# A change to a kernel

A Trainium2 kernel in raw Bass. Each change is traced through the code before it is run; then its result is given, and at the end why.

## The inputs

From the reference program:

~~~python
kernel_name = 'mk_perceiver_d1_seqx_r4_1c950a'
~~~

The reference program's inputs, by name, type and shape:

~~~text
x: float32 [64, 64, 256]
ctx_1024: float32 [64, 256, 256]
L0_xattn_Wq: float32 [256, 256]
L0_xattn_bq: float32 [256]
L0_xattn_Wkv: float32 [512, 256]
L0_xattn_bkv: float32 [512]
L0_xattn_q_gamma: float32 [16]
L0_xattn_q_beta: float32 [16]
L0_xattn_k_gamma: float32 [16]
L0_xattn_k_beta: float32 [16]
L0_xattn_Wproj: float32 [256, 256]
L0_xattn_bproj: float32 [256]
L0_attn_Wq: float32 [256, 256]
L0_attn_bq: float32 [256]
L0_attn_Wk: float32 [256, 256]
L0_attn_bk: float32 [256]
L0_attn_Wv: float32 [256, 256]
L0_attn_bv: float32 [256]
L0_attn_Wo: float32 [256, 256]
L0_attn_bo: float32 [256]
L0_attn_J_attn: float32 [16, 16, 16]
L0_attn_lambda_attn: float32 []
L0_ffn_router_w: float32 [256, 16]
L0_ffn_gate_w: float32 [16, 256, 128]
L0_ffn_up_w: float32 [16, 256, 128]
L0_ffn_down_w: float32 [16, 128, 256]
L0_ffn_shared_gate_w: float32 [256, 256]
L0_ffn_shared_up_w: float32 [256, 256]
L0_ffn_shared_down_w: float32 [256, 256]
~~~

## The kernel

This version passes the check below. Parts that the changes do not touch are left out, as marked.

~~~python
from contextlib import ExitStack
import numpy as np
import concourse.bass as bass
from concourse import mybir
ALU = mybir.AluOpType
ACT = mybir.ActivationFunctionType
AX = mybir.AxisListType
F32 = mybir.dt.float32
BF16 = mybir.dt.bfloat16
F32R = mybir.dt.float32r
I32 = mybir.dt.int32
U32 = mybir.dt.uint32
P = 128
DIM = 256
H, HD = 16, 16
B, N, M = 64, 64, 256
TOK = B * N
TILES = TOK // P
KD = DIM // P
HG = P // HD
G = H // HG
QG = 4
HP = H // 2
E, F = 16, 128
PAIRS = 2 * TOK
SLOTS = PAIRS // P + E
DEEP = 4
EPS = 1e-5
MASKED = -1e30
MAGIC = 1597463007.0
C_XT, C_Q = 1, 2
C_K, C_V = (0, 3), (4, 5)
C_USES, C_BANKS = 6, 2
A_QT, A_KT = 0, (1, 2)
A_MAX = 3
A_S = 11
A_OT = 19
A_USES, A_BANKS = 20, 2
B_XT, B_QK, B_V, B_QJ = 0, 1, 2, 3
B_S, B_PT, B_O = (4, 5), (6, 7), (8, 9)
B_WO, B_HT, B_GU, B_ST, B_Y = 10, 11, 12, 13, 14
B_USES, B_BANKS = 15, 3
class Event:
    def __init__(self, sem, k=1, per=1):
        self.sem, self.k, self.per = sem, k, per
    def of(self, tile):
        return tile * self.per + self.k
def freed(eng, event, tile, buffers=1):
    if not isinstance(tile, int) or tile >= buffers:
        eng.wait_ge(event.sem, tile * event.per + (event.k - buffers * event.per))
def ahead(eng, event, j, lag):
    if not isinstance(j, int) or j >= lag:
        eng.wait_ge(event.sem, event.of(j - lag))
def column(t, j):
    return t[:, j:j + 1] if isinstance(j, int) else t[:, bass.ds(j, 1)]
def row(t, j):
    return t[:, j, :] if isinstance(j, int) else t[:, bass.ds(j, 1), :].rearrange("p o m -> p (o m)")
def block_of(t, j):
    return t[j] if isinstance(j, int) else t[bass.ds(j, 1), :, :].rearrange("o p m -> p (o m)")
def perceiver_block(nc, w, out):
    x, ctxT = w["x"], w["ctxT"]
    with ExitStack() as ctx:
        def sb(name, shape, dt=F32):
            return ctx.enter_context(nc.sbuf_tensor(name, shape, dt))
        def sem(name):
            return ctx.enter_context(nc.semaphore(name))
# ... lines 67 to 70 left out
        wa = {n: sb("wa_" + n, [P, KD, DIM]) for n in "qkvo"}
        jmix = sb("jmix", [P, QG, P])
        w_route = sb("w_route", [P, KD, E])
        ws_gu = sb("ws_gu", [P, KD, 2 * DIM])
        ws_down = sb("ws_down", [P, KD, DIM])
        cols = sb("cols", [P, 15])
# ... lines 77 to 83 left out
        before = sb("before", [P, P])
# ... lines 85 to 125 left out
        x1T = sb("x1T", [P, KD, P])
# ... lines 127 to 178 left out
        rows_d = nc.dram_tensor("normalised_rows", (TOK, DIM), F32, kind="Internal").ap()
        base_d = nc.dram_tensor("rows_without_experts", (TOK, DIM), F32, kind="Internal").ap()
        y_d = nc.dram_tensor("expert_rows", (SLOTS * P, DIM), F32, kind="Internal").ap()
        ringC = ctx.enter_context(nc.psum_tensor("ringC", [P, C_BANKS, 512], F32))
        ringA = ctx.enter_context(nc.psum_tensor("ringA", [P, A_BANKS, 512], F32))
        oA = ctx.enter_context(nc.psum_tensor("oA", [P, 512], F32))
        ringB = ctx.enter_context(nc.psum_tensor("ringB", [P, B_BANKS, 512], F32))
        def bankA(u):
            return ringA[:, u % A_BANKS, :]
        def bankC(u):
            return ringC[:, u % C_BANKS, :]
        def bankB(u):
            return ringB[:, u % B_BANKS, :]
        def ring(name, banks, uses):
            full = [sem(f"full{name}{k}") for k in range(banks)]
            free = [sem(f"free{name}{k}") for k in range(banks)]
            return ([Event(full[u % banks], u // banks + 1, uses // banks) for u in range(uses)],
                    [Event(free[u % banks], u // banks + 1, uses // banks) for u in range(uses)])
        fullC, freeC = ring("C", C_BANKS, C_USES)
        fullA, freeA = ring("A", A_BANKS, A_USES)
        fullB, freeB = ring("B", B_BANKS, B_USES)
        def claim(pe, free, banks, u, tile):
            if u >= banks:
                pe.wait_ge(free[u - banks].sem, free[u - banks].of(tile))
            else:
                freed(pe, free[u + len(free) - banks], tile)
        def claimA(pe, u, tile):
            claim(pe, freeA, A_BANKS, u, tile)
        def claimC(pe, u, tile):
            claim(pe, freeC, C_BANKS, u, tile)
        def claimB(pe, u, tile):
            claim(pe, freeB, B_BANKS, u, tile)
        x1_ready, x2_ready, su_ready, qkT_ready = freeA[A_OT], freeB[B_WO], freeB[B_GU], freeB[B_QK]
# ... lines 212 to 229 left out
        def chain(name, *steps):
            one = sem(name)
            return {n: Event(one, k + 1, len(steps)) for k, n in enumerate(steps)}
# ... lines 233 to 253 left out
        def bank(k):
            return ringC[:, k, :] if k < 2 else ringA[:, k - 2, :] if k < 4 else oA[:, :] if k == 4 else ringB[:, k - 5, :]
        block = ctx.enter_context(nc.Block())
        def rounds(eng, count, body, drain=0):
            for c in range(DEEP):
                body(c, c, 0)
            with eng.Fori(1, count // DEEP) as n:
                for c in range(DEEP):
                    body(n * DEEP + c, c, n)
            for c in range(drain):
                body(count + c, c, count // DEEP)
        def tiles(eng, step):
            for e in range(5):
                step(*(e - lag if e >= lag else None for lag in range(5)), (e - 1) % 2)
            with eng.Fori(2, TILES // 2 - 1) as n:
                for odd in range(2):
                    step(*(n * 2 + (odd + 1 - lag) for lag in range(5)), odd)
            for e in range(TILES - 1, TILES + 4):
                step(*(e - lag if e - lag < TILES else None for lag in range(5)), (e - 1) % 2)
# ... lines 273 to 275 left out
        def _(sp):
            def load(dst, src, done=weights_in):
                sp.dma_start(dst, src).then_inc(done, 16)
            def halves(name):
                return w[name].rearrange("(k p) n -> p k n", p=P)
            def load_cross_weights():
                load(cols[:, :], w["cols"])
                load(rows[:, :, :], w["rows"].partition_broadcast(P))
                load(wx_kv_in, halves("wx_kv"))
                load(wx_q[:, :, :], halves("wx_q"))
                load(wx_o[:, :, :], w["wx_o"])
                load(wa["o"][:, :, :], halves("wa_o"))
                load(ident[:, :], w["ident"])
                load(headmask[:, :], w["headmask"])
            def load_self_weights():
                for dst, name in ((wa["q"], "wa_q"), (wa["k"], "wa_k"), (wa["v"], "wa_v"), (w_route, "w_route"),
                                  (ws_down, "ws_down")):
                    load(dst[:, :, :], halves(name), self_weights_in)
                load(ws_gu[:, :, 0:DIM], halves("ws_gate"), self_weights_in)
                load(ws_gu[:, :, DIM:2 * DIM], halves("ws_up"), self_weights_in)
                load(jmix[:, :, :], w["jmix"], self_weights_in)
                load(quadmask[:, :], w["quadmask"], self_weights_in)
                load(causal[:, :], w["causal"], self_weights_in)
            def load_expert_weights():
                load(before[:, :], w["before"], expert_weights_in)
                load(numbers[:, :], w["numbers"].partition_broadcast(P), expert_weights_in)
                load(lane_no[:, :], w["lane_no"], expert_weights_in)
                load(w_down[:, :, :], w["e_down"].rearrange("e f d -> f e d"), expert_weights_in)
                for k in range(KD):
                    for half, name in enumerate(("e_gate", "e_up")):
                        load(w_gu[:, k, :, half * F:(half + 1) * F], w[name][:, k * P:(k + 1) * P, :].rearrange("e p f -> p e f"),
                             expert_weights_in)
            def load_tile(c):
                freed(sp, ev["ct_rest_ready"], c)
                for k in range(KD):
                    here = ctx_d[c, k] if isinstance(c, int) else \
                        ctx_d[bass.ds(c, 1), k, :, :, :].rearrange("o p b m -> p (o b) m")
                    sp.dma_start(ct_in[:, k, :, :], here).then_inc(ctx_in[k], 16)
                freed(sp, ev["xn_ready"], c)
                freed(sp, ev["xres_ready"], c)
                sp.dma_start(xt[:, :], block_of(x_d, c)).then_inc(x_in, 16)
            def step(e, c, a, b, d, s):
                if e is not None:
                    load_tile(e)
                if isinstance(e, int) and e == 0:
                    load_self_weights()
                if isinstance(e, int) and e == 2:
                    load_expert_weights()
                if d is not None:
                    sp.wait_ge(ev["h_ready"].sem, ev["h_ready"].of(d))
                    sp.dma_start(block_of(rows_t, d), h[:, :]).then_inc(h_out, 16)
                    sp.wait_ge(freeB[B_Y].sem, freeB[B_Y].of(d))
                    sp.dma_start(block_of(base_t, d), base[:, :]).then_inc(base_out, 16)
            rows_t = rows_d.rearrange("(t p) d -> t p d", p=P)
# ... lines 330 to 334 left out
            def store_y(j, c, n):
                sp.wait_ge(ev["y_ready"].sem, ev["y_ready"].of(j))
                sp.dma_start(block_of(y_t, j), y[:, c, :]).then_inc(y_out[c], 16)
            rounds(sp, SLOTS, store_y)
            def store_out(t, c, n):
                ahead(sp, ev["half_summed"], t, DEEP)
                sp.dma_start(base4[:, c, :], block_of(base_t, t)).then_inc(base_in[c], 16)
                if not isinstance(t, int) or t >= 2:
                    store_last(t - 2, (c - 2) % DEEP, n)
            def store_last(t, c, n):
                sp.wait_ge(ev["res_ready"].sem, ev["res_ready"].of(t))
                sp.dma_start(block_of(out_t, t), res[:, c, :]).then_inc(out_done[c], 16)
# ... lines 347 to 353 left out
        def _(pe):
            pe.wait_ge(setup_dve, 1)
            for side, wo in ((0, wx_o), (1, wa["o"])):
                for k in range(2):
                    mm = pe.matmul(ringA[:, side, 0:DIM], bcol[:, 2 * side + k, :], wo[:, k, :], start=(k == 0), stop=(k == 1))
            mm.then_inc(setup_pe, 1)
            pe.wait_ge(weights_set, 1)
            def context_product(c, s, u, jj, part, halves=(0, 1)):
                if 0 in halves:
                    claimC(pe, u, c)
                if u == C_K[0] and 0 in halves:
                    pe.wait_ge(ev["ct_rest_ready"].sem, ev["ct_rest_ready"].of(c))
                for half in halves:
                    j = 2 * jj + half
                    for k in range(KD):
                        for n, (left, right) in enumerate(((ct, wx_kv), (ct, wx_kv_rest), (ct_rest, wx_kv))):
                            mm = pe.matmul(bankC(u)[:, half * DIM:(half + 1) * DIM],
                                           left[:, s, k, j // 2, (j % 2) * P:(j % 2 + 1) * P],
                                           right[:, k, part * DIM:(part + 1) * DIM],
                                           start=(k == 0 and n == 0), stop=(k == 1 and n == 2))
                if 1 in halves:
                    mm.then_inc(fullC[u].sem, 1)
            def turn(claim_, u, bank, full, src, tile):
                claim_(pe, u, tile)
                for k in range(KD):
                    mm = pe.transpose(bank(u)[:, k * P:(k + 1) * P], src[:, k * P:(k + 1) * P], ident[:, :])
                mm.then_inc(full[u].sem, 1)
            def project(claim_, u, bank, full, lhs, rhs, tile, n=DIM):
                claim_(pe, u, tile)
                for k in range(KD):
                    mm = pe.matmul(bank(u)[:, 0:n], lhs(k), rhs[:, k, 0:n], start=(k == 0), stop=(k == 1))
                mm.then_inc(full[u].sem, 1)
            def keys_turned(a, g):
                claimA(pe, A_KT[g], a)
                if g == 0:
                    pe.wait_ge(ev["kn23_ready"].sem, ev["kn23_ready"].of(a))
                for j in range(4):
                    mm = pe.transpose(bankA(A_KT[g])[:, j * P:(j + 1) * P], kn[:, j, g * P:(g + 1) * P], ident[:, :])
                mm.then_inc(fullA[A_KT[g]].sem, 1)
            def rough_scores(a, rounds_):
                for r in rounds_:
                    b, g, half = r // 4, r // 2 % 2, r % 2
                    u = A_MAX + r
                    claimA(pe, u, a)
                    if r == 0:
                        pe.wait_ge(freeA[A_KT[1]].sem, freeA[A_KT[1]].of(a))
                    if r in (0, 2):
                        pe.wait_ge(ev[f"qbdb{g}_ready"].sem, ev[f"qbdb{g}_ready"].of(a))
                    for c in range(2):
                        hh = 4 * half + 2 * c
                        mm = pe.matmul(bankA(u)[:, c * M:(c + 1) * M], qbdb[:, g, b, hh:hh + 2, :].rearrange("p a n -> p (a n)"),
                                       kTb[:, g, b * M:(b + 1) * M], start=True, stop=True)
                    mm.then_inc(fullA[u].sem, 1)
            def scores(a, r):
                b, g, mc = r // 4, r // 2 % 2, r % 2
                u = A_S + r
                claimA(pe, u, a)
                pe.matmul(bankA(u), kT[:, g, b * M + mc * P:b * M + (mc + 1) * P],
                          qbd[:, g, b, :, :].rearrange("p a n -> p (a n)"), start=True, stop=False)
                pe.wait_ge(ev[f"shift{b}_ready"].sem, ev[f"shift{b}_ready"].of(a))
                pe.matmul(bankA(u), negones[:, :], shift[:, b, 4 * g:4 * g + 4, :].rearrange("p a n -> p (a n)"),
                          start=False, stop=True).then_inc(fullA[u].sem, 1)
            def weighted(a, q):
                b, g = q // 2, q % 2
                pe.wait_ge(freeA[A_S + 2 * q + 1].sem, freeA[A_S + 2 * q + 1].of(a))
                if q == 0:
                    freed(pe, ev["on1_ready"], a)
                if q == 2:
                    pe.wait_ge(ev["on0_ready"].sem, ev["on0_ready"].of(a))
                for p4 in range(4):
                    hp = 4 * g + p4
                    for mc in range(2):
                        mm = pe.matmul(oA[:, hp * 34:hp * 34 + 33], pt[:, q % 2, mc, p4 * P:(p4 + 1) * P],
                                       va[:, 2 * b + mc, hp, 0:33], start=(mc == 0), stop=(mc == 1))
                mm.then_inc(ev[f"pv{q}"].sem, 1)
            def heads_turned(a):
                claimA(pe, A_OT, a)
                for b in range(2):
                    pe.wait_ge(ev[f"on{b}_ready"].sem, ev[f"on{b}_ready"].of(a))
                    mm = pe.transpose(bankA(A_OT)[:, b * P:(b + 1) * P], on[:, b, :, :].rearrange("p a d -> p (a d)"), ident[:, :])
                mm.then_inc(fullA[A_OT].sem, 1)
            def self_qk(b):
                if isinstance(b, int) and b == 0:
                    pe.wait_ge(self_weights_in, 16 * 10)
                claimB(pe, B_QK, b)
                pe.wait_ge(freeB[B_XT].sem, freeB[B_XT].of(b))
                for s, wt in enumerate((wa["q"], wa["k"])):
                    for g in range(G):
                        at = (s * G + g) * P
                        for k in range(KD):
                            mm = pe.matmul(bankB(B_QK)[:, at:at + P], wt[:, k, g * P:(g + 1) * P], x1T[:, k, :],
                                           start=(k == 0), stop=(k == 1))
                mm.then_inc(fullB[B_QK].sem, 1)
            def self_mix(b):
                if isinstance(b, int) and b == 0:
                    pe.wait_ge(self_weights_set, 1)
                claimB(pe, B_QJ, b)
                pe.wait_ge(ev["q4_ready"].sem, ev["q4_ready"].of(b))
                for q4 in range(QG):
                    mm = pe.matmul(bankB(B_QJ)[:, q4 * P:(q4 + 1) * P], jmix[:, q4, :], qk4[:, 0, q4, :], start=True, stop=True)
                mm.then_inc(fullB[B_QJ].sem, 1)
            def self_scores(b, g):
                claimB(pe, B_S[g], b)
                pe.wait_ge(bdt_ready.sem, bdt_ready.of(b))
                pe.wait_ge(qkT_ready.sem, qkT_ready.of(b))
                for p4 in range(4):
                    q4, j = 2 * g + p4 // 2, p4 % 2
                    for bb in range(2):
                        at = (p4 * 2 + bb) * N
                        mm = pe.matmul(bankB(B_S[g])[:, at:at + N],
                                       bd[:, q4, bb, 2 * j:2 * j + 2, :].rearrange("p a n -> p (a n)"),
                                       qk4[:, 1, q4, bb * N:(bb + 1) * N], start=True, stop=True)
                mm.then_inc(fullB[B_S[g]].sem, 1)
            def probs_turned(b, g):
                claimB(pe, B_PT[g], b)
                pe.wait_ge(ev["pn_ready"].sem, ev["pn_ready"].of(b))
                for p4 in range(4):
                    hp = 4 * g + p4
                    mm = pe.transpose(bankB(B_PT[g])[:, p4 * P:(p4 + 1) * P],
                                      pn[:, 2 * hp:2 * hp + 2, :].rearrange("p a n -> p (a n)"), ident[:, :])
                mm.then_inc(fullB[B_PT[g]].sem, 1)
            def self_weighted(b, bb):
                claimB(pe, B_O[bb], b)
                if bb == 0:
                    pe.wait_ge(freeB[B_V].sem, freeB[B_V].of(b))
                    pe.wait_ge(freeB[B_PT[1]].sem, freeB[B_PT[1]].of(b))
                pe.matmul(bankB(B_O[bb])[0:32, 0:HD], v2[:, 0, 0, :], v2[:, 0, 0, 0:HD], start=True, stop=True)
                lo = bb * N
                for g in range(G):
                    for odd in range(2):
                        for p4 in range(4):
                            hp = 4 * g + p4
                            mm = pe.matmul(bankB(B_O[bb])[32 * p4:32 * p4 + 32, g * N:(g + 1) * N],
                                           v2[lo:lo + N, hp, odd, :], pT[lo:lo + N, hp, odd * N:(odd + 1) * N],
                                           start=(odd == 0), stop=(odd == 1))
                mm.then_inc(fullB[B_O[bb]].sem, 1)
            def step(e, c, a, b, d, s):
                if c is not None:
                    context_product(c, s, C_K[0], 0, 0, (0,))
                if d is not None:
                    pe.wait_ge(su_ready.sem, su_ready.of(d))
                    turn(claimB, B_ST, bankB, fullB, su, d)
                if c is not None:
                    context_product(c, s, C_K[0], 0, 0, (1,))
                if d is not None:
                    pe.wait_ge(freeB[B_ST].sem, freeB[B_ST].of(d))
                    project(claimB, B_Y, bankB, fullB, lambda k: suT[:, k, :], ws_down, d)
                if b is not None:
                    pe.wait_ge(ev["x1n_ready"].sem, ev["x1n_ready"].of(b))
                    turn(claimB, B_XT, bankB, fullB, x1n, b)
                if a is not None:
                    rough_scores(a, (0, 1))
                if b is not None:
                    self_qk(b)
                if c is not None:
                    pe.wait_ge(ev["xn_ready"].sem, ev["xn_ready"].of(c))
                    turn(claimC, C_XT, bankC, fullC, xn, c)
                if a is not None:
                    rough_scores(a, (2, 3))
                if b is not None:
                    project(claimB, B_V, bankB, fullB, lambda k: x1T[:, k, :], wa["v"], b)
                if a is not None:
                    rough_scores(a, (4,))
                if c is not None:
                    pe.wait_ge(freeC[C_XT].sem, freeC[C_XT].of(c))
                    project(claimC, C_Q, bankC, fullC, lambda k: xnT[:, k, :], wx_q, c)
                if a is not None:
                    rough_scores(a, (5,))
                    rough_scores(a, (6, 7))
                if b is not None:
                    self_mix(b)
                if a is not None:
                    for r in range(4):
                        scores(a, r)
                    weighted(a, 0)
                if b is not None:
                    self_scores(b, 0)
                    self_scores(b, 1)
                if a is not None:
                    weighted(a, 1)
                    scores(a, 4)
                    scores(a, 5)
                if c is not None:
                    context_product(c, s, C_K[1], 1, 0)
                if a is not None:
                    weighted(a, 2)
                    scores(a, 6)
                    scores(a, 7)
# ... lines 542 to 553 left out
                if b is not None:
                    pe.wait_ge(o2T_ready.sem, o2T_ready.of(b))
                    project(claimB, B_WO, bankB, fullB, lambda k: o2T[:, k, :, :].rearrange("p a n -> p (a n)"), wa["o"], b)
                if c is not None:
                    context_product(c, s, C_V[1], 1, 1)
# ... lines 559 to 567 left out
                if b is not None:
                    pe.wait_ge(ev["h_ready"].sem, ev["h_ready"].of(b))
                    turn(claimB, B_HT, bankB, fullB, h, b)
                if c is not None:
                    keys_turned(c, 0)
                if b is not None:
                    pe.wait_ge(ev["hT_ready"].sem, ev["hT_ready"].of(b))
                    for k in range(KD):
                        mm = pe.matmul(bankB(B_HT)[:, DIM:DIM + E], hT[:, k, :], w_route[:, k, :], start=(k == 0), stop=(k == 1))
                    mm.then_inc(ev["route_full"].sem, 1)
                    project(claimB, B_GU, bankB, fullB, lambda k: hT[:, k, :], ws_gu, b, 2 * DIM)
                if c is not None:
                    keys_turned(c, 1)
# ... lines 581 to 590 left out
            def place(t, c, n):
                for k in range(2):
                    q = 2 * (c % 2) + k
                    if k == 0:
                        pe.wait_ge(ev["hot_ready"].sem, ev["hot_ready"].of(t))
                    mm = pe.matmul(bank(2)[:, 0:2 * SLOTS], at_slot[:, q, :], at_column[:, q, :], start=False, stop=False,
                                   skip_group_check=True)
                mm.then_inc(ev["hot_used"].sem, 1)
# ... lines 599 to 601 left out
            def expert(j, c, n):
                if not isinstance(j, int) or j < SLOTS:
                    pe.reg_load(lies_at[c], column(weights_at_i[0:1, :], j))
                def now(lag):
                    i = j - lag
                    return not isinstance(i, int) or 0 <= i < SLOTS, i, (c - lag) % DEEP
                go, i, s = now(0)
                if go:
# ... lines 610 to 615 left out
                if go:
                    col = pe.snap(lies_at[s], min_val=0, max_val=(E - 1) * DIM)
                    pe.wait_ge(ev["rowsT_ready"].sem, ev["rowsT_ready"].of(i))
                    ahead(pe, ev["esu_ready"], i, 2)
                    for k in range(KD):
                        mm = pe.matmul(bank(2 + s % 2)[:, 0:2 * F], xgT[:, s % 2, k * P:(k + 1) * P],
                                       w_gu[:, k, :, :].rearrange("p e f -> p (e f)")[:, bass.ds(col, 2 * F)],
# ... lines 623 to 641 left out
        def _(act):
            act.wait_ge(weights_set, 1)
            def values(c, jj):
                u = C_V[jj]
                act.wait_ge(fullC[u].sem, fullC[u].of(c))
                if jj == 0:
                    freed(act, ev["pv3"], c)
                act.activation(va[:, 2 * jj:2 * jj + 2, :, 0:32],
                               bankC(u).rearrange("p (j h d) -> p j h d", j=2, d=32), ACT.Copy).then_inc(freeC[u].sem, 1)
            def squares(c, jj):
                u = C_K[jj]
                act.wait_ge(freeC[u].sem, freeC[u].of(c))
                freed(act, ev[("k_sum01", "k_sum23")[jj]], c)
                act.activation(ksq[:, 2 * jj:2 * jj + 2, :], kc[:, 2 * jj:2 * jj + 2, :], ACT.Square)\
                    .then_inc(ev[("k_sq01", "k_sq23")[jj]].sem, 1)
            def exponential(a, r):
                act.wait_ge(fullA[A_S + r].sem, fullA[A_S + r].of(a))
                q = r // 2
                if r % 2 == 0:
                    if q >= 2:
                        act.wait_ge(ev[f"pv{q - 2}"].sem, ev[f"pv{q - 2}"].of(a))
                    else:
                        freed(act, ev[f"pv{q + 2}"], a)
                act.activation(pt[:, q % 2, r % 2, :], bankA(A_S + r), ACT.Exp).then_inc(freeA[A_S + r].sem, 1)
            def rows_of(dst, bank_, full, done, b):
                act.wait_ge(full.sem, full.of(b))
                act.copy(dst[:, :, :].rearrange("p k n -> p (k n)"), bank_[:, 0:DIM]).then_inc(done.sem, 1)
            def keys_in(c, g):
                act.wait_ge(fullA[A_KT[g]].sem, fullA[A_KT[g]].of(c))
                if g == 0:
                    freed(act, fullA[A_S + 7], c)
                act.activation(kT[:, g, :], bankA(A_KT[g]), ACT.Identity, bias=cols[:, 3:4], scale=cols[:, 2:3])
                act.activation(kTb[:, g, :], bankA(A_KT[g]), ACT.Identity, bias=cols[:, 3:4], scale=cols[:, 2:3])\
                    .then_inc(freeA[A_KT[g]].sem, 1)
            def queries_or_keys(b, side, done):
                act.wait_ge(fullB[B_QK].sem, fullB[B_QK].of(b))
                freed(act, fullB[B_S[1]], b)
                for q4 in range(QG):
                    g, lo = q4 // 2, q4 % 2 * (P // 2)
                    raw = bankB(B_QK)[lo:lo + P // 2, (side * G + g) * P:(side * G + g + 1) * P]
                    bias = cols[lo:lo + P // 2, 4 + 2 * side + g:5 + 2 * side + g]
                    quarter = cols[lo:lo + P // 2, 13 + g:14 + g]
                    act.activation(qk4[P // 2:P, side, q4, :], raw, ACT.Tanh, bias=bias)
                    ins = act.activation(qk4[0:P // 2, side, q4, :], raw, ACT.Identity,
                                         bias=bias if side else quarter, scale=1.0 if side else HD ** -0.5)
                ins.then_inc(done.sem, 1)
            def rough_queries(a, g):
                act.wait_ge(ev[f"qbd{g}_ready"].sem, ev[f"qbd{g}_ready"].of(a))
                act.copy(qbdb[:, g, :, :, :], qbd[:, g, :, :, :]).then_inc(ev[f"qbdb{g}_ready"].sem, 1)
            def step(e, c, a, b, d, s):
                if d is not None:
                    freed(act, fullB[B_Y], d)
                    rows_of(suT, bankB(B_ST), fullB[B_ST], freeB[B_ST], d)
                if b is not None:
                    freed(act, fullB[B_V], b)
                    rows_of(x1T, bankB(B_XT), fullB[B_XT], freeB[B_XT], b)
                if a is not None:
                    rough_queries(a, 1)
                if b is not None:
                    queries_or_keys(b, 0, ev["q4_ready"])
                if c is not None:
                    freed(act, fullC[C_Q], c)
                    rows_of(xnT, bankC(C_XT), fullC[C_XT], freeC[C_XT], c)
                if b is not None:
                    queries_or_keys(b, 1, qkT_ready)
                if c is not None:
                    squares(c, 0)
                if b is not None:
                    act.wait_ge(fullB[B_V].sem, fullB[B_V].of(b))
                    freed(act, fullB[B_O[1]], b)
                    vv = bankB(B_V)[:, 0:DIM].rearrange("p (h o d) -> p h o d", o=2, d=HD)
                    act.activation(v2[:, :, 0, 0:HD], vv[:, :, 0, :], ACT.Copy)
                    act.activation(v2[:, :, 1, HD:2 * HD], vv[:, :, 1, :], ACT.Copy).then_inc(freeB[B_V].sem, 1)
                if c is not None:
                    act.wait_ge(freeC[C_Q].sem, freeC[C_Q].of(c))
# ... lines 717 to 730 left out
                if b is not None:
                    for g in range(G):
                        act.wait_ge(fullB[B_PT[g]].sem, fullB[B_PT[g]].of(b))
                        if g == 0:
                            freed(act, fullB[B_O[1]], b)
                        act.copy(pT[:, 4 * g:4 * g + 4, :].rearrange("p a n -> p (a n)"), bankB(B_PT[g])).then_inc(freeB[B_PT[g]].sem, 1)
                if b is not None:
                    freed(act, fullB[B_WO], b)
                    for bb in range(2):
                        act.wait_ge(fullB[B_O[bb]].sem, fullB[B_O[bb]].of(b))
                        act.activation(o2T[:, :, bb, :], bankB(B_O[bb])[:, 0:P].rearrange("p (g n) -> p g n", g=G), ACT.Copy)\
                            .then_inc(freeB[B_O[bb]].sem, 1)
                if c is not None:
                    values(c, 0)
# ... lines 745 to 752 left out
                if c is not None:
                    act.wait_ge(fullA[A_QT].sem, fullA[A_QT].of(c))
                    freed(act, ev["qbd1_ready"], c)
                    act.activation(qT[:, :, :].rearrange("p k n -> p (k n)"), bankA(A_QT)[:, 0:DIM], ACT.Identity,
                                   bias=cols[:, 1:2], scale=cols[:, 0:1]).then_inc(freeA[A_QT].sem, 1)
                if b is not None:
                    freed(act, fullB[B_GU], b)
                    rows_of(hT, bankB(B_HT), fullB[B_HT], ev["hT_ready"], b)
                if c is not None:
                    keys_in(c, 0)
                if b is not None:
                    act.wait_ge(fullB[B_GU].sem, fullB[B_GU].of(b))
                    freed(act, ev["sg_ready"], b)
                    act.activation(th[:, :], bankB(B_GU)[:, 0:DIM], ACT.Tanh, scale=0.5).then_inc(ev["th_ready"].sem, 1)
                if c is not None:
                    keys_in(c, 1)
                    rough_queries(c, 0)
            tiles(act, step)
            act.wait_ge(routed, 2)
            act.activation(prob, tmp, ACT.Exp).then_inc(exps_ready, 1)
            act.wait_ge(ids_ready, 1)
            def expert(j, c, n):
                def now(lag):
                    i = j - lag
                    return not isinstance(i, int) or 0 <= i < SLOTS, i, (c - lag) % DEEP
                go, i, s = now(0)
                if go:
                    act.wait_ge(ev["rows_turned"].sem, ev["rows_turned"].of(i))
                    ahead(act, ev["gu_ready"], i, 2)
                    act.copy(xgT[:, s % 2, :], bank(s % 2)[:, 0:DIM]).then_inc(ev["rowsT_ready"].sem, 1)
                go, i, s = now(1)
                if go:
# ... lines 785 to 794 left out
        def _(pool):
# ... lines 796 to 843 left out
            def gather(j, c, n):
                if not (isinstance(n, int) and n == 0):
                    pool.wait_ge(rows_in[c], 16 * n)
                pool.tensor_copy(now_ids[:, c:c + 1], column(ids, j)).then_inc(ev["ids_copied"].sem, 1)
                pool.wait_ge(ev["ids_copied"].sem, ev["ids_copied"].of(j))
                ahead(pool, ev["rows_turned"], j, DEEP)
                pool.tensor_tensor(idle[:, :], lane_no[:, :], lane_no[:, :], ALU.add)
                pool.indirect_dma_start(out=xg[:, c, :], out_offset=None, in_=rows_d[:, :],
                                        in_offset=bass.IndirectOffsetOnAxis(ap=now_ids[:, c:c + 1], axis=0)).then_inc(rows_in[c], 16)
# ... lines 853 to 870 left out
        def _(dve):
# ... lines 872 to 876 left out
            dve.wait_ge(weights_in, 16 * 8)
            dve.tensor_copy(bcol, cols[:, 9:13].unsqueeze(2).to_broadcast([P, 4, P])).then_inc(setup_dve, 1)
            dve.tensor_reduce(wmean[:, :, 0:H], wx_q[:, :, :].rearrange("p k (h d) -> p k h d", d=HD), AX.X, ALU.add)
            dve.tensor_reduce(wmean[:, :, H:2 * H], wx_kv_in[:, :, 0:DIM].rearrange("p k (h d) -> p k h d", d=HD), AX.X, ALU.add)
# ... lines 881 to 893 left out
            dve.tensor_tensor(wx_kv_rest[:, :, :], wx_kv_in, wx_kv[:, :, :].bitcast(F32), ALU.subtract)
            dve.tensor_scalar(cols[:, 0:2], cols[:, 0:2], HD ** -0.5, None, ALU.mult)
            dve.tensor_scalar(cols[:, 13:15], cols[:, 4:6], HD ** -0.5, None, ALU.mult)
            dve.wait_ge(setup_pe, 1)
            dve.tensor_tensor(rows[:, 2:4, :], ringA[:, 0:2, 0:DIM], rows[:, 2:4, :], ALU.add).then_inc(weights_set, 1)
            dve.wait_ge(weights_set, 1)
            def normalise(t, ln, src, dst, pre, done):
                dve.bn_stats(ln[:, 0:6], src[:, :]).then_inc(ev[pre + "_stats"].sem, 1)
                dve.wait_ge(ev[pre + "_stats"].sem, ev[pre + "_stats"].of(t))
                dve.memset(ln[:, 15:16], 0.0)
                dve.bn_aggr(ln[:, 6:8], ln[:, 0:6]).then_inc(ev[pre + "_meanvar"].sem, 1)
                dve.wait_ge(ev[pre + "_meanvar"].sem, ev[pre + "_meanvar"].of(t))
                dve.tensor_scalar(ln[:, 8:9], ln[:, 7:8], EPS, None, ALU.add).then_inc(ev[pre + "_veps"].sem, 1)
            def normalised(t, ln, src, dst, pre, done):
                dve.wait_ge(ev[pre + "_rstd"].sem, ev[pre + "_rstd"].of(t))
                dve.tensor_scalar(dst[:, :], src[:, :], ln[:, 6:7], ln[:, 9:10], ALU.subtract, ALU.mult).then_inc(ev[done].sem, 1)
            def keys(a, jj):
                u = C_K[jj]
                dve.wait_ge(fullC[u].sem, fullC[u].of(a))
                if jj == 0:
                    freed(dve, ev["kn23_ready"], a)
                dve.tensor_tensor(kc[:, 2 * jj:2 * jj + 2, :], bankC(u).rearrange("p (j n) -> p j n", j=2),
                                  rows[:, 1, :].unsqueeze(1).to_broadcast([P, 2, DIM]), ALU.add).then_inc(freeC[u].sem, 1)
            def sums(a, jj):
                dve.wait_ge(ev[("k_sq01", "k_sq23")[jj]].sem, ev[("k_sq01", "k_sq23")[jj]].of(a))
                dve.tensor_reduce(ss[:, H * (1 + 2 * jj):H * (3 + 2 * jj)],
                                  ksq[:, 2 * jj:2 * jj + 2, :].rearrange("p j (h d) -> p (j h) d", d=HD), AX.X, ALU.add)\
                    .then_inc(ev[("k_sum01", "k_sum23")[jj]].sem, 1)
# ... lines 922 to 940 left out
            def blocks(dst, src, mask):
                shape = [P, 2, mask.shape[1], N]
                return dict(out=dst, in0=src.unsqueeze(2).to_broadcast(shape),
                            in1=mask[:, :].unsqueeze(1).unsqueeze(3).to_broadcast(shape), op=ALU.mult)
            def query_blocks(c, g):
                dve.tensor_tensor(**blocks(qbd[:, g, :, :, :], qT[:, g, :].rearrange("p (b n) -> p b n", b=2), headmask))\
                    .then_inc(ev[f"qbd{g}_ready"].sem, 1)
            def maxima(a, rounds_):
                for r in rounds_:
                    bb, u = r // 4, A_MAX + r
                    dve.wait_ge(fullA[u].sem, fullA[u].of(a))
                    if r % 4 == 0:
                        freed(dve, ev[f"shift{bb}_ready"], a)
                    dve.tensor_reduce(mx[:, bb, 2 * (r % 4):2 * (r % 4) + 2], bankA(u).rearrange("p (c m) -> p c m", c=2),
                                      AX.X, ALU.max).then_inc(freeA[u].sem, 1)
            def heads_out(a, bb):
                oo = oA[:, 0:HP * 34].rearrange("p (a e) -> p a e", e=34)
                dve.wait_ge(ev[f"pv{2 * bb + 1}"].sem, ev[f"pv{2 * bb + 1}"].of(a))
                dve.reciprocal(rz[:, bb, :], oo[:, :, 32]).then_inc(ev[f"rz{bb}"].sem, 1)
                dve.wait_ge(ev[f"rz{bb}"].sem, ev[f"rz{bb}"].of(a))
                freed(dve, fullA[A_OT], a)
                for odd in range(2):
                    lo = odd * N
                    dve.tensor_tensor(on[lo:lo + N, bb, :, :], oo[lo:lo + N, :, odd * HD:(odd + 1) * HD],
                                      rz[lo:lo + N, bb, :].unsqueeze(2).to_broadcast([N, HP, HD]), ALU.mult)\
                        .then_inc(ev[(f"onlo{bb}", f"on{bb}_ready")[odd]].sem, 1)
            def step(e, c, a, b, d, s):
                if d is not None:
                    dve.wait_ge(fullB[B_Y].sem, fullB[B_Y].of(d))
                    if not isinstance(d, int) or d > 0:
                        dve.wait_ge(base_out, 16 * d)
                    dve.tensor_tensor(base[:, :], bankB(B_Y)[:, 0:DIM], x2[:, :], ALU.add).then_inc(freeB[B_Y].sem, 1)
                if c is not None:
                    dve.wait_ge(x_in, c * 16 + 16)
                    normalise(c, lnA, xt, xn, "a", "xn_ready")
                    keys(c, 0)
                    freed(dve, fullC[C_XT], c)
                    normalised(c, lnA, xt, xn, "a", "xn_ready")
                if a is not None:
                    maxima(a, (0, 1))
                    maxima(a, (2, 3, 4))
                if c is not None:
                    dve.wait_ge(fullC[C_Q].sem, fullC[C_Q].of(c))
                    dve.tensor_tensor(qc[:, :], bankC(C_Q)[:, 0:DIM], rows[:, 0, :], ALU.add).then_inc(freeC[C_Q].sem, 1)
                if a is not None:
                    maxima(a, (5, 6, 7))
                if b is not None:
                    if isinstance(b, int) and b == 0:
                        dve.wait_ge(self_weights_in, 16 * 10)
                        dve.tensor_scalar(jmix[P // 2:P, :, :], jmix[P // 2:P, :, :], cols[P // 2:P, 8:9], None, ALU.mult)
                        dve.tensor_scalar(ws_down[:, :, :], ws_down[:, :, :], 0.5, None, ALU.mult).then_inc(self_weights_set, 1)
                    dve.wait_ge(fullB[B_QJ].sem, fullB[B_QJ].of(b))
                    freed(dve, fullB[B_S[1]], b)
                    for q4 in range(QG):
                        ins = dve.tensor_tensor(**blocks(bd[:, q4, :, :, :], bankB(B_QJ)[:, q4 * P:(q4 + 1) * P]
                                                         .rearrange("p (b n) -> p b n", b=2), quadmask))
                    ins.then_inc(bdt_ready.sem, 1)
                if e is not None:
                    for k in range(KD):
                        dve.wait_ge(ctx_in[k], e * 16 + 16)
                    freed(dve, fullC[C_V[1]], e, buffers=2)
                    dve.tensor_copy(ct[:, 1 - s, :, :, :], ct_in[:, :, :, :]).then_inc(ev["ct_ready"].sem, 1)
                if c is not None:
                    dve.wait_ge(ev["q_sq"].sem, ev["q_sq"].of(c))
                    dve.tensor_reduce(ss[:, 0:H], qsq[:, :].rearrange("p (h d) -> p h d", d=HD), AX.X, ALU.add).then_inc(ev["q_sum"].sem, 1)
                if b is not None:
                    for g in range(G):
                        dve.wait_ge(fullB[B_S[g]].sem, fullB[B_S[g]].of(b))
                        if g == 0:
                            freed(dve, ev["sh_ready"], b)
                        dve.scalar_tensor_tensor(sc[:, 8 * g:8 * g + 8, :], bankB(B_S[g]).rearrange("p (a n) -> p a n", n=N), 1.0,
                                                 causal[:, :].unsqueeze(1).to_broadcast([P, 8, N]), ALU.mult, ALU.add)\
                            .then_inc(freeB[B_S[g]].sem, 1)
                    for g in range(G):
                        dve.wait_ge(freeB[B_S[g]].sem, freeB[B_S[g]].of(b))
                    dve.tensor_reduce(mx2[:, :], sc[:, :, :], AX.X, ALU.max).then_inc(ev["mx2_ready"].sem, 1)
                if a is not None:
# ... lines 1018 to 1036 left out
                if b is not None:
                    dve.wait_ge(fullB[B_WO].sem, fullB[B_WO].of(b))
                    dve.wait_ge(ev["x1b_ready"].sem, ev["x1b_ready"].of(b))
                    freed(dve, freeB[B_Y], b)
                    dve.tensor_tensor(x2[:, :], bankB(B_WO)[:, 0:DIM], x1b[:, :], ALU.add).then_inc(x2_ready.sem, 1)
                    dve.wait_ge(x2_ready.sem, x2_ready.of(b))
                    normalise(b, lnC, x2, h, "c", "h_ready")
                if b is not None:
                    freed(dve, fullB[B_HT], b)
                    if not isinstance(b, int) or b > 0:
                        dve.wait_ge(h_out, 16 * b)
                    normalised(b, lnC, x2, h, "c", "h_ready")
# ... lines 1049 to 1056 left out
                if a is not None:
                    freed(dve, fullB[B_XT], a)
                    normalised(a, lnB, x1, x1n, "b", "x1n_ready")
                if b is not None:
                    dve.wait_ge(ev["route_full"].sem, ev["route_full"].of(b))
                    dve.tensor_copy(row(logits, b), bankB(B_HT)[:, DIM:DIM + E]).then_inc(freeB[B_HT].sem, 1)
                if c is not None:
                    dve.wait_ge(freeA[A_QT].sem, freeA[A_QT].of(c))
# ... lines 1065 to 1067 left out
                if b is not None:
                    dve.wait_ge(ev["th_ready"].sem, ev["th_ready"].of(b))
                    dve.scalar_tensor_tensor(sg[:, :], th[:, :], 1.0, bankB(B_GU)[:, 0:DIM], ALU.add, ALU.mult).then_inc(ev["sg_ready"].sem, 1)
                    dve.wait_ge(ev["sg_ready"].sem, ev["sg_ready"].of(b))
                    freed(dve, fullB[B_ST], b)
                    dve.tensor_tensor(su[:, :], sg[:, :], bankB(B_GU)[:, DIM:2 * DIM], ALU.mult).then_inc(su_ready.sem, 1)
                if c is not None:
                    query_blocks(c, 1)
# ... lines 1076 to 1079 left out
            def link(ins):
                steps[0] += 1
                ins.then_inc(routed, 1)
                dve.wait_ge(routed, steps[0])
            def te(v):
                return v.rearrange("p (t e) -> p t e", e=E)
            def by_tile(v):
                return v.unsqueeze(2).to_broadcast([P, TILES, E])
# ... lines 1088 to 1145 left out
            def hots(t, c, n):
                if not isinstance(t, int) or t >= 2:
                    dve.wait_ge(ev["hot_used"].sem, ev["hot_used"].of(t - 2))
                for k in range(2):
                    q = 2 * (c % 2) + k
                    dve.tensor_scalar(at_slot[:, q, :], lane, column(in_tile[:, k, :], t), None, ALU.is_equal)
                    dve.tensor_scalar(at_column[:, q, 0:SLOTS], slot_tile, column(of_tile[:, k, :], t), lane_no[:, :],
                                      ALU.is_equal, ALU.mult)
                    ins = dve.tensor_scalar(at_column[:, q, SLOTS:2 * SLOTS], slot_tile, column(of_tile[:, k, :], t),
                                            column(tile_no, t), ALU.is_equal, ALU.mult)
                ins.then_inc(ev["hot_ready"].sem, 1)
# ... lines 1157 to 1162 left out
                def now(lag):
                    i = j - lag
                    return not isinstance(i, int) or 0 <= i < SLOTS, i, (c - lag) % DEEP
# ... lines 1166 to 1182 left out
            def combine(t, c, n):
                dve.wait_ge(base_in[c], 16 * n + 16)
                dve.wait_ge(yg_in[c], 32 * n + 32)
                if not (isinstance(n, int) and n == 0):
                    dve.wait_ge(out_done[c], 16 * n)
                dve.scalar_tensor_tensor(res[:, c, :], yg[:, c, 0, :], column(coef[:, 0, :], t), base4[:, c, :], ALU.mult, ALU.add)\
                    .then_inc(ev["half_summed"].sem, 1)
                dve.wait_ge(ev["half_summed"].sem, ev["half_summed"].of(t))
                dve.scalar_tensor_tensor(res[:, c, :], yg[:, c, 1, :], column(coef[:, 1, :], t), res[:, c, :], ALU.mult, ALU.add)\
                    .then_inc(ev["res_ready"].sem, 1)
            rounds(dve, TILES, combine)
def laid_out(a):
    def t(m):
        return np.ascontiguousarray(m.T)
    def col(v):
        return v.reshape(-1, P).T
    def per_head(v):
        return np.tile(v, HG).reshape(P, 1)
# ... lines 1201 to 1203 left out
    jmix = np.zeros((QG, 2, H // QG, HD, 2, H // QG, HD), f32)
# ... lines 1205 to 1208 left out
    d = {
# ... lines 1210 to 1216 left out
        "cols": np.ascontiguousarray(np.concatenate(
            [per_head(a["L0_xattn_q_gamma"]), per_head(a["L0_xattn_q_beta"]),
             per_head(a["L0_xattn_k_gamma"]), per_head(a["L0_xattn_k_beta"]),
             col(a["L0_attn_bq"]), col(a["L0_attn_bk"]), np.tile(a["L0_attn_lambda_attn"].reshape(1, 1), (P, 1)),
# ... lines 1221 to 1230 left out
        "causal": np.tile(np.where(q[None] > q[:, None], MASKED, 0).astype(f32), (2, 1)),
    }
    return {n: np.ascontiguousarray(v) for n, v in d.items()}
def kernel(**inputs):
    import numpy as _np
    import concourse.bacc as _bacc
    from concourse import mybir as _mybir
    from concourse.bass_utils import run_bass_kernel_spmd as _run
    nc = _bacc.Bacc("TRN2", target_bir_lowering=False, num_devices=1)
    arrays = laid_out({n: _np.asarray(a) for n, a in inputs.items()})
    aps = {n: nc.dram_tensor(f"in_{n}", a.shape, _mybir.dt.from_np(a.dtype), kind="ExternalInput").ap() for n, a in arrays.items()}
    out = nc.dram_tensor("out", (TOK, DIM), F32, kind="ExternalOutput").ap()
    perceiver_block(nc, aps, out)
    r = _run(nc, [{f"in_{n}": a for n, a in arrays.items()}], core_ids=[0])
    return r.results[0]["out"].reshape(B, N, DIM)
~~~

## The check

Each version is built for the chip and then run in the instruction-level simulator with its race detector on. The run must end, and the outputs must be finite and agree with the reference within bounds. A version can fail by a data race, a semaphore race, a deadlock, NaN or inf, wrong values, a read of memory that it has not written, or a refusal by the build. The simulator fills memory that was never written with NaN and refuses most reads of bytes that still belong to an earlier tile. The race detector takes semaphore waits and drains, with what follows from them, as order. Queue order serves between TensorE's matmuls and transposes, except in the row-tile case below; on another engine it does not order a compute instruction's write after an earlier compute instruction's read, whatever the distance. It also counts as data races, when nothing orders them, two engines on one PSUM bank and 32-partition quadrant, reads included; two matmuls from different row tiles of one tiling mode into one bank and quadrant; and two Pool instructions in which different Q7 cores both read or both write the same 16 partitions, the cores being counted from each operand's start partition. A wait on an engine's compute instruction covers its earlier compute instructions. Most reads of SBUF or PSUM bytes last written under another tensor's name are refused, padding included.

## Change 1, to the kernel above

~~~diff
--- before.py
+++ after.py
@@ -432,18 +432,19 @@
                     pe.wait_ge(ev[f"on{b}_ready"].sem, ev[f"on{b}_ready"].of(a))
                     mm = pe.transpose(bankA(A_OT)[:, b * P:(b + 1) * P], on[:, b, :, :].rearrange("p a d -> p (a d)"), ident[:, :])
                 mm.then_inc(fullA[A_OT].sem, 1)
-            def self_qk(b):
-                if isinstance(b, int) and b == 0:
-                    pe.wait_ge(self_weights_in, 16 * 10)
-                claimB(pe, B_QK, b)
-                pe.wait_ge(freeB[B_XT].sem, freeB[B_XT].of(b))
-                for s, wt in enumerate((wa["q"], wa["k"])):
-                    for g in range(G):
-                        at = (s * G + g) * P
-                        for k in range(KD):
-                            mm = pe.matmul(bankB(B_QK)[:, at:at + P], wt[:, k, g * P:(g + 1) * P], x1T[:, k, :],
-                                           start=(k == 0), stop=(k == 1))
-                mm.then_inc(fullB[B_QK].sem, 1)
+            def self_qk(b, side):
+                if side == 0:
+                    if isinstance(b, int) and b == 0:
+                        pe.wait_ge(self_weights_in, 16 * 10)
+                    claimB(pe, B_QK, b)
+                    pe.wait_ge(freeB[B_XT].sem, freeB[B_XT].of(b))
+                for g in range(G):
+                    at = (side * G + g) * P
+                    for k in range(KD):
+                        mm = pe.matmul(bankB(B_QK)[:, at:at + P], wa["qk"[side]][:, k, g * P:(g + 1) * P], x1T[:, k, :],
+                                       start=(k == 0), stop=(k == 1))
+                if side == 1:
+                    mm.then_inc(fullB[B_QK].sem, 1)
             def self_mix(b):
                 if isinstance(b, int) and b == 0:
                     pe.wait_ge(self_weights_set, 1)
@@ -502,14 +503,20 @@
                     pe.wait_ge(ev["x1n_ready"].sem, ev["x1n_ready"].of(b))
                     turn(claimB, B_XT, bankB, fullB, x1n, b)
                 if a is not None:
-                    rough_scores(a, (0, 1))
-                if b is not None:
-                    self_qk(b)
+                    rough_scores(a, (0,))
+                if b is not None:
+                    self_qk(b, 0)
+                if a is not None:
+                    rough_scores(a, (1,))
+                if b is not None:
+                    self_qk(b, 1)
+                if a is not None:
+                    rough_scores(a, (2,))
                 if c is not None:
                     pe.wait_ge(ev["xn_ready"].sem, ev["xn_ready"].of(c))
                     turn(claimC, C_XT, bankC, fullC, xn, c)
                 if a is not None:
-                    rough_scores(a, (2, 3))
+                    rough_scores(a, (3,))
                 if b is not None:
                     project(claimB, B_V, bankB, fullB, lambda k: x1T[:, k, :], wa["v"], b)
                 if a is not None:
@@ -518,11 +525,11 @@
                     pe.wait_ge(freeC[C_XT].sem, freeC[C_XT].of(c))
                     project(claimC, C_Q, bankC, fullC, lambda k: xnT[:, k, :], wx_q, c)
                 if a is not None:
-                    rough_scores(a, (5,))
-                    rough_scores(a, (6, 7))
+                    rough_scores(a, (5, 6,))
                 if b is not None:
                     self_mix(b)
                 if a is not None:
+                    rough_scores(a, (7,))
                     for r in range(4):
                         scores(a, r)
                     weighted(a, 0)
@@ -696,6 +703,7 @@
                     freed(act, fullB[B_V], b)
                     rows_of(x1T, bankB(B_XT), fullB[B_XT], freeB[B_XT], b)
                 if a is not None:
+                    rough_queries(a, 0)
                     rough_queries(a, 1)
                 if b is not None:
                     queries_or_keys(b, 0, ev["q4_ready"])
@@ -766,7 +774,6 @@
                     act.activation(th[:, :], bankB(B_GU)[:, 0:DIM], ACT.Tanh, scale=0.5).then_inc(ev["th_ready"].sem, 1)
                 if c is not None:
                     keys_in(c, 1)
-                    rough_queries(c, 0)
             tiles(act, step)
             act.wait_ge(routed, 2)
             act.activation(prob, tmp, ACT.Exp).then_inc(exps_ready, 1)
~~~

### Trace

**Step 1. The hunks.**
- Hunk 1: `self_qk(b)` becomes `self_qk(b, side)`. Bank `B_QK` (ringB bank 1) is filled in two calls; claim and waits sit in side 0, the `fullB[B_QK]` increment in side 1.
- Hunk 2 (PE step): the order becomes rough 0, qk side 0, rough 1, qk side 1, rough 2, turn `C_XT`, rough 3. Banks of ringA, ringB and ringC.
- Hunk 3 (PE step): rough 5 and 6 come together, then `self_mix(b)`, then rough 7, then `scores`.
- Hunk 4 (ACT step): `rough_queries(a, 0)` is added before `rough_queries(a, 1)`. Buffers `qbd`, `qbdb`; events `qbd0_ready`, `qbdb0_ready`.
- Hunk 5 (ACT step): `rough_queries(c, 0)` is removed from the end.

**Step 2. Does the split `self_qk` keep its waits and its accumulation groups?**
Side 0 holds `self_weights_in` >= 160, `claimB(pe, B_QK, b)` and the wait on `freeB[B_XT]`. Side 1 follows on the same queue, so those waits precede it. The column starts are `at` = 0, 128 for side 0 and 256, 384 for side 1, as before, and `wa["qk"[side]]` selects `wa["q"]` then `wa["k"]`. Each group is start on k = 0, stop on k = 1, finished before the next begins. The rough round in between writes ringA, another bank. The Trainium skill's PSUM page says that a starting matmul clears bits but not data over its own 2 KiB bank and its quadrants, so a finished group keeps its values. The single increment on the last matmul of side 1 covers side 0, because matmuls complete in program order. Closed.

**Step 3. Can rough 1 or rough 2, now earlier or split, stall PE on something later in its own queue?**
Rough r uses u = 3 + r. Claims: r = 0 waits `freeA[1]`, r = 1 waits `freeA[2]`, r = 2 waits `freeA[3]` (maximum 0), r = 3 waits `freeA[4]` (maximum 1). Rough 2 now precedes `turn(claimC, C_XT, ...)`. DVE runs `maxima(a, (0, 1))` after `normalised(c, ...)`, whose printed waits are `a_rstd` and `freed(dve, fullC[C_XT], c)`. That last one concerns tile c - 1, not the turn that PE has yet to issue. `keys(c, 0)` waits for the context product at the head of the PE step. Nothing printed there needs the later turn. The producer of `a_rstd` lies in the left-out Pool code; its input comes from DVE's `normalise`, earlier in the step.

**Step 4. Does moving `rough_queries(…, 0)` starve PE or break the data order?**
With the lags, c of one step is a of the next, so each tile still gets one call. ACT now meets it after `rows_of(x1T, ...)`, which waits for `fullB[B_XT]`. PE issues that turn before rough 0, and rough 0 waits for `qbdb0_ready.of(a)`. ACT's earlier `suT` copy waits for the `B_ST` turn, also ahead on PE. There is no cycle.

For the overwrite of `qbdb[:, 0]`: its last readers are rough rounds 0, 1, 4 and 5 of tile a - 1. In the preceding step, `keys_in(c, 0)` holds `freed(act, fullA[A_S + 7], c)`, a PE increment after those rounds. ACT still passes that wait before the moved copy.

For the next overwrite of `qbd[:, 0]`: DVE waits `freeA[A_QT].of(c)` before the left-out lines 1065 to 1067. That increment is on an ACT instruction behind the moved copy in the same queue, and a wait on an engine's compute instruction covers its earlier compute instructions. The move holds.

**Step 5. `self_mix` now stands before rough 7. What does it wait for?**
`claimB(pe, B_QJ, b)` has u = 3, so it waits for `freeB[0]`, ACT's `x1T` copy, long ahead. `q4_ready.of(b)` comes from ACT's `queries_or_keys(b, 0, ...)`, which needs `fullB[B_QK]` from side 1 and the previous tile's `fullB[B_S[1]]`. Neither needs rough 7. For a middle trip, b = 10, a = 11, that is all: self_mix runs, then rough 7, whose claim (u = 10) waits `freeA[8]`, maximum 5; DVE produces it once rough 5 is full. The middle trips are sound.

The first tile has one wait more: `if isinstance(b, int) and b == 0: pe.wait_ge(self_weights_set, 1)`. Who increments it, and after what?

**Step 6. The first tile by hand.**
In `tiles`, `for e in range(5)` passes `e - lag` for lags 0 to 4. At e = 3 the arguments are e = 3, c = 2, a = 1, b = 0, d = None, all plain integers, so the conditional wait is emitted on PE.

PE at e = 3, in the new order: `rough_scores(a, (5, 6,))`, then `self_mix(0)` with `pe.wait_ge(self_weights_set, 1)`, then `rough_scores(1, (7,))`.

DVE at e = 3: `maxima(a, (5, 6, 7))` with a = 1, and only after it
`dve.wait_ge(self_weights_in, 16 * 10)`, the `jmix` scaling, and `dve.tensor_scalar(ws_down[:, :, :], ...).then_inc(self_weights_set, 1)`.

Inside `maxima`, r = 7 has u = 3 + 7 = 10 and does `dve.wait_ge(fullA[10].sem, fullA[10].of(1))`. That increment sits on the last matmul of `rough_scores(1, (7,))`.

The ring arithmetic: bank 10 % 2 = 0, per = 20 // 2 = 10, k = 10 // 2 + 1 = 6, so `of(1)` = 16. Bank 0 uses go up by one in order u = 0, 2, 4, ..., so after round 5 of tile 1 (u = 8) the semaphore is 15. The 16th increment is round 7's and no other can stand in for it.

So DVE waits for PE's round 7, PE's round 7 stands behind the wait on `self_weights_set`, and the increment of that semaphore stands behind DVE's wait. The cycle is closed.

**Step 7. Could another increment open the cycle?**
The only printed increment of `self_weights_set` is the `ws_down` one. Its definition is in left-out lines; the name is matched by the jmix scaling that `self_mix` must follow, so an increment elsewhere would defeat that order. In the old order, rounds 6 and 7 preceded `self_mix`, so DVE could finish `maxima` and reach the scaling. The new order removes exactly that.

**Step 8. Does anything fail before e = 3?**
At e = 0 and 1 there is no a or b. At e = 2, a = 0 and b is None: the moved copy and rounds 0 to 7 run without any `self_mix`, and steps 3 and 4 found them ordered. The new order introduces no new operand shape or buffer, so the build has nothing new to refuse.

**Step 9. Weighing.**
The split of `self_qk` and the moved ACT copy hold. The placing of round 7 after `self_mix` makes PE and DVE wait on each other at tile b = 0, a = 1, on every schedule, since both queues are in program order. The forecast is a deadlock in the fourth step of the pipeline, before any later result can matter.

Verdict before the run: it deadlocks (chance of passing: 3 in 100).

### Result

The version deadlocked.

~~~text
DeadlockException: Deadlock detected!
simulate(): machine quiescent with 12 timeline(s) still parked — deadlock:
  Core 0: PE waits for DVE, DVE waits for PE.
  The program has branches, so an instruction said to be still to come may never run.
  Core 0: PE is stuck at I-664 (EventSemaphore, just before kernel.py:454): self_weights_set (Sem118) is 0 and must be >= 1. DVE I-5041 (TensorScalarPtr, kernel.py:998) would add 1, but comes 2 instructions after I-5038, where DVE is stuck.
  Core 0: DVE is stuck at I-5038 (TensorReduce, kernel.py:961): fullA0 (Sem104) is 15 and must be >= 16. PE I-671 (Matmult, kernel.py:404) would add 1, but comes 6 instructions after I-664, where PE is stuck; 64 more instructions would add to it.
  Core 0: ACT is stuck at I-3324 (EventSemaphore, just before kernel.py:672): fullA1 (Sem105) is 15 and must be >= 16. PE I-675 (Matmult, kernel.py:414) would 
~~~

## Trying a fix

Step 6 found this: PE at I-664 is its `self_weights_set` wait in `self_mix(0)`, DVE at I-5038 its round 7 maximum, `fullA0` 15 of 16. The repair must free the scaling from round 7; moving it ahead of that maximum keeps PE's new order.

~~~diff
--- before.py
+++ after.py
@@ -990,11 +990,11 @@
                     dve.wait_ge(fullC[C_Q].sem, fullC[C_Q].of(c))
                     dve.tensor_tensor(qc[:, :], bankC(C_Q)[:, 0:DIM], rows[:, 0, :], ALU.add).then_inc(freeC[C_Q].sem, 1)
+                if isinstance(b, int) and b == 0:
+                    dve.wait_ge(self_weights_in, 16 * 10)
+                    dve.tensor_scalar(jmix[P // 2:P, :, :], jmix[P // 2:P, :, :], cols[P // 2:P, 8:9], None, ALU.mult)
+                    dve.tensor_scalar(ws_down[:, :, :], ws_down[:, :, :], 0.5, None, ALU.mult).then_inc(self_weights_set, 1)
                 if a is not None:
                     maxima(a, (5, 6, 7))
                 if b is not None:
-                    if isinstance(b, int) and b == 0:
-                        dve.wait_ge(self_weights_in, 16 * 10)
-                        dve.tensor_scalar(jmix[P // 2:P, :, :], jmix[P // 2:P, :, :], cols[P // 2:P, 8:9], None, ALU.mult)
-                        dve.tensor_scalar(ws_down[:, :, :], ws_down[:, :, :], 0.5, None, ALU.mult).then_inc(self_weights_set, 1)
                     dve.wait_ge(fullB[B_QJ].sem, fullB[B_QJ].of(b))
                     freed(dve, fullB[B_S[1]], b)
~~~

The scaling now needs only the ten weight loads, which SP issued at e = 0, and DVE's earlier work. So `self_weights_set` rises, `self_mix(0)` runs, and round 7 fills its bank. No printed instruction reads `jmix` or `ws_down` earlier, and no count changes. The remaining risk is a later fault hidden so far, such as an order in left-out lines that rested on the old place of `rough_queries`; it seems small. Chance of passing: 90 in 100.

The patched version passed the check.

The run confirms that PE and DVE no longer wait on each other at the first tile, and that the rest of the change holds with the patch, its hunks not tested one by one; the patched version was not run on a chip. The patch cures the fault. At that tile the maxima of rounds 5 to 7 now queue behind the scalings. Issuing round 7 before `self_mix(b)` should mend it too (not run), so the repair did not have to free the scaling from round 7.

## Why change 1 failed

The rule comes from the code: PE and DVE each issue their own queue in order, so a wait holds everything behind it, and work that a wait depends on may not itself need anything queued behind that wait. Before the change, PE issued every rough round of tile `a` ahead of `self_mix(b)`, so DVE could finish its maxima and reach the scalings.

A chip would be harmed too (not run): the waits can never be met, and the Trainium skill's page on debugging hangs names an unsatisfiable set of semaphore waits as a cause of hangs.

The trace in hindsight. Step 6 decided it, and the message bears it out.

Step 7 leaned on left-out lines when it took the printed `ws_down` increment as the only one; the message, which names one DVE instruction as the adder, settles that doubt. Step 4 placed the block product for g = 0 in left-out lines, and step 3 the `a_rstd` producer. The deadlocked run reached only the first tiles and could not settle the later ones; the patched version ran to the end and passed, which bears out both steps for all tiles in the simulator.

To carry over. When a wait is moved ahead of other work on one queue, find the instruction that makes its increment and check that nothing it depends on, on its own queue or through another, needs the work just pushed behind the wait. Where the wait stands only in the first tile, trace that tile, since middle trips do not carry it.
